# A change to a kernel

A Trainium2 kernel in Tile for eight cores. Each change is traced through the code before it is run; then its result is given, and at the end why.

## The inputs

From the reference program:

~~~python
kernel_name = 'mk_adaln_ffn_d1_seqx_r8_b09360'
~~~

The reference program's inputs, by name, type and shape, before any split over the cores:

~~~text
x: bfloat16 [4, 256, 256]
cond_1024: bfloat16 [4, 128]
L0_cond_W3: bfloat16 [128, 256]
L0_cond_b3: bfloat16 [256]
L0_cond_W2: bfloat16 [256, 256]
L0_cond_b2: bfloat16 [256]
L0_ffn_ln_w: bfloat16 [256]
L0_ffn_ff_ln_w: bfloat16 [256]
L0_ffn_wq: bfloat16 [256, 2048]
L0_ffn_wk: bfloat16 [256, 512]
L0_ffn_wv: bfloat16 [256, 512]
L0_ffn_wo: bfloat16 [2048, 256]
L0_ffn_wg: bfloat16 [256, 16]
L0_ffn_w1: bfloat16 [16, 256, 256]
L0_ffn_w3: bfloat16 [16, 256, 256]
L0_ffn_w2: bfloat16 [16, 256, 256]
~~~

## The kernel

This version passes the check below. Lines that stand in the diff are not repeated here, as marked.

~~~python
from contextlib import ExitStack
import ml_dtypes
import numpy as np
import concourse.bass as bass
import concourse.tile as tile
from concourse import mybir
F32 = mybir.dt.float32
BF = mybir.dt.bfloat16
ACT = mybir.ActivationFunctionType
ALU = mybir.AluOpType
AX = mybir.AxisListType
NEG = -1.0e30
PAD = -3.0e38
EPS = 1e-05
def input_shard_spec():
# ... lines 16 to 67 stand in the diff
        nc.scalar.dma_start(rows[:, 2, :], row("L0_cond_b2"))
# ... lines 69 to 77 stand in the diff
        wv = cp.tile([128, 2, 512], BF, name="wv")
        nc.sync.dma_start(wv[:], ins["L0_ffn_wv"][:, :].rearrange("(k p) n -> p k n", p=128))
        for b in range(1, 4):
            nc.sync.dma_start(wq[b][:], wqv[b])
        nc.sync.dma_start(rows[:, 4, :], row("L0_ffn_ff_ln_w"))
        wo = cp.tile([128, 16, 256], BF, name="wo")
# ... lines 84 to 92 stand in the diff
                wm[key, q] = cp.tile([128, 4, 2, 256], BF, name=f"{key}_{q}")
                for k in range(2):
                    nc.sync.dma_start(
# ... lines 96 to 142 stand in the diff
                nc.tensor.matmul(pbs[:, m : m + 1], lhsT=w2c[:, k, 128 * m : 128 * m + 128], rhs=s2[:, k : k + 1], start=(k == 0), stop=False)
            nc.tensor.matmul(pbs[:, m : m + 1], lhsT=rows[:, 2, 128 * m : 128 * m + 128], rhs=one1, start=False, stop=True)
            nc.tensor.matmul(pbs[:, 2 + m : 3 + m], lhsT=rows[:, 3, 128 * m : 128 * m + 128], rhs=one1, start=True, stop=True)
        bcol = cp.tile([128, 4], F32, name="bcol")
        nc.vector.tensor_copy(bcol[:], pbs[:])
        cT = cp.tile([128, 2, 256], BF, name="cT")
        hT = cp.tile([128, 2, 256], BF, name="hT")
        sq = cp.tile([128, 2, 256], BF, name="sq")
        for m in range(2):
            pct = bank("a", [128, 256])
            for k in range(2):
                nc.tensor.matmul(pct[:], lhsT=w2s[:, k, 128 * m : 128 * m + 128], rhs=xT[:, k, :], start=(k == 0), stop=(k == 1))
            if m == 0:
# ... lines 156 to 189 stand in the diff
            ku = wp.tile([128, 2, n, 64], BF, name="ku")
# ... lines 191 to 271 stand in the diff
                    else:
                        nc.tensor.matmul(po[0:64, j, :], lhsT=p0[:, 0:64], rhs=v0, start=False, stop=True)
                        nc.tensor.matmul(po[64:128, j, :], lhsT=p0[:, 64:128], rhs=v0, start=False, stop=False)
                        nc.tensor.matmul(po[64:128, j, :], lhsT=p0[:, 128:192], rhs=v1, start=False, stop=True)
                rs = wp.tile([128, 4], F32, name="rs")
                nc.vector.reciprocal(rs[:], po[:, :, 64])
# ... lines 278 to 310 stand in the diff
            nc.tensor.matmul(pco[:], lhsT=s2[:, k : k + 1].broadcast_to([128, 128]), rhs=w2c[:, k, :], start=False, stop=False)
        nc.tensor.matmul(pco[:], lhsT=ones[0:1, 0:128], rhs=rows[:, 2, :], start=False, stop=True)
        c_own = cp.tile([128, 256], F32, name="c_own")
        nc.scalar.activation(c_own[:], pco[:], ACT.Relu)
        pf = bank("a", [128, 2])
        for k in range(2):
            nc.tensor.matmul(pf[:, k : k + 1], lhsT=rows[:, 4, 128 * k : 128 * k + 128], rhs=one1, start=True, stop=True)
        ffw = cp.tile([128, 2], F32, name="ffw")
        nc.vector.tensor_copy(ffw[:], pf[:])
# ... lines 320 to 330 stand in the diff
        stage_av(3)
        stage_wo(3)
        x2 = cp.tile([128, 256], F32, name="x2")
        nc.vector.tensor_tensor(x2[:], px2[:], c_own[:], ALU.add)
        junk = cp.tile([128, 256], BF, name="junk")
        ss2 = cp.tile([128, 1], F32, name="ss2")
        nc.vector.scalar_tensor_tensor(junk[:], x2[:], 1.0, x2[:], ALU.mult, ALU.mult, accum_out=ss2[:])
        ms2 = cp.tile([128, 1], F32, name="ms2")
        nc.vector.tensor_scalar(ms2[:], ss2[:], 1.0 / 256.0, EPS, ALU.mult, ALU.add)
        ri2 = cp.tile([128, 1], F32, name="ri2")
        nc.gpsimd.tensor_tensor(ri2[:], ms2[:], nhalf[:, 0:1], ALU.pow)
        h2 = cp.tile([128, 256], BF, name="h2")
# ... lines 343 to 349 stand in the diff
        xx = cp.tile([128, 256], F32, name="xx")
        nc.gpsimd.tensor_tensor(xx[:], x2[:], x_own[:], ALU.add)
        plg = bank("o", [128, 16])
        for k in range(2):
            nc.tensor.matmul(plg[:], lhsT=h2T[:, k, :], rhs=wg[:, k, :], start=(k == 0), stop=(k == 1))
        nc.vector.tensor_copy(lg[:, 0:16], plg[:])
        top = cp.tile([128, 8], F32, name="top")
        nc.vector.max(top[:], lg[:, 0:16])
        nm = cp.tile([128, 1], F32, name="nm")
        nc.vector.tensor_scalar(nm[:], top[:, 0:1], -1.0, None, ALU.mult)
        ge = cp.tile([128, 16], F32, name="ge")
        i_exp = nc.scalar.activation(ge[:], lg[:, 0:16], ACT.Exp, bias=nm[:])
        nc.vector.tensor_copy(t8[:, 0:4], top[:, 0:4])
        zap = cp.tile([128, 32], F32, name="zap")
        nc.vector.match_replace(zap[:], t8[:], lg[:], 3.0e38)
        sel = cp.tile([128, 16], F32, name="sel")
        nc.vector.tensor_tensor(sel[:], zap[:, 0:16], lg[:, 0:16], ALU.not_equal)
        gs = cp.tile([128, 16], F32, name="gs")
        gsum = cp.tile([128, 1], F32, name="gsum")
        nc.vector.scalar_tensor_tensor(gs[:], ge[:], 1.0, sel[:], ALU.mult, ALU.mult, accum_out=gsum[:])
        gr = cp.tile([128, 1], F32, name="gr")
        nc.vector.reciprocal(gr[:], gsum[:])
        gate = cp.tile([128, 16], BF, name="gate")
        nc.vector.tensor_scalar(gate[:], gs[:], gr[:], None, ALU.mult)
        gbc = cp.tile([128, 16, 128], BF, name="gbc")
# ... lines 375 to 383 stand in the diff
            pp = {"w1": bank(tg, [128, 4, 128]), "w3": bank(tg, [128, 4, 128])}
            for key in ("w1", "w3"):
                for i in range(4):
# ... lines 387 to 424 stand in the diff
~~~

## The check

Each version is built for the chip and then run in the instruction-level simulator with its race detector on. The run must end, and the outputs must be finite and agree with the reference within bounds. A version can fail by a data race, a semaphore race, a deadlock, NaN or inf, wrong values, a read of memory that it has not written, or a refusal by the build. The simulator fills memory that was never written with NaN and refuses most reads of bytes that still belong to an earlier tile. Tile gives a tile its slot at its first write; tiles of one tag take their slots in the order in which the code first writes them, while other ready work may be reordered; a deadlock over slots is found when the kernel is built. The race detector takes semaphore waits and drains, with what follows from them, as order. Queue order serves between TensorE's matmuls and transposes, except in the row-tile case below; on another engine it does not order a compute instruction's write after an earlier compute instruction's read, whatever the distance. It also counts as data races, when nothing orders them, two engines on one PSUM bank and 32-partition quadrant, reads included; two matmuls from different row tiles of one tiling mode into one bank and quadrant; and two Pool instructions in which different Q7 cores both read or both write the same 16 partitions, the cores being counted from each operand's start partition. A wait on an engine's compute instruction covers its earlier compute instructions. Most reads of SBUF or PSUM bytes last written under another tensor's name are refused, padding included.

## Change 1, to the kernel above

~~~diff
--- before.py
+++ after.py
@@ -16,52 +16,47 @@
     ab = ("core_a", "core_b")
     return {"x": (ab, None, None), "cond_1024": (ab, None)}
 def _own(par):
-    return np.concatenate([np.arange(64 * s, 64 * s + 64) for s in (par, 3 - par)])
+    return np.concatenate([np.arange(64 * s, 64 * s + 64) for s in (par, 2 + par)])
 def _rope():
     half = 32
     inv = (1.0 / 150000.0 ** (np.arange(half, dtype=np.float32) / np.float32(half))).astype(np.float32)
     ang = np.arange(256, dtype=np.float32)[:, None] * inv[None, :]
-    return np.cos(ang).astype(np.float32), np.sin(ang).astype(np.float32)
+    cos, sin = np.cos(ang).astype(np.float32), np.sin(ang).astype(np.float32)
+    return np.concatenate([cos, cos], 1), np.concatenate([-sin, sin], 1)
 def _const_core():
     cos, sin = _rope()
     res = []
     for par in range(2):
         own = _own(par)
-        qt = np.concatenate([cos[own].T, cos[own].T, sin[own].T, sin[own].T], 0) / 8.0
         m = np.where(np.arange(256)[None, :] <= own[:, None], 0.0, NEG).astype(np.float32)
-        dup = np.concatenate([m[64:128, 128:256], m[64:128, 128:256]], 0)
-        res.append(np.concatenate([qt, m, dup], 1))
+        near = np.concatenate([m[0:64, 0:128]] * 2, 0)
+        far = np.concatenate([m[64:128, 128:256]] * 2, 0)
+        res.append(np.concatenate([cos[own] / 8.0, sin[own] / 8.0, m, near, far], 1))
     return np.concatenate(res, 0).astype(ml_dtypes.bfloat16)
 def _const_all():
-    cos, sin = _rope()
-    kt = np.zeros((128, 2, 2, 64), np.float32)
-    for t in range(2):
-        c, s = cos[128 * t : 128 * t + 128], sin[128 * t : 128 * t + 128]
-        kt[:, 0, t] = np.concatenate([c, c], 1)
-        kt[:, 1, t] = np.concatenate([-s, s], 1)
-    return np.concatenate([np.eye(128), kt.reshape(128, 256)], 1).astype(ml_dtypes.bfloat16)
+    tabs = [t[128 * i : 128 * i + 128] for t in _rope() for i in range(2)]
+    return np.concatenate(tabs, 1).astype(ml_dtypes.bfloat16)
 def kernel(tc: tile.TileContext, ins: dict, outs: list) -> None:
     nc = tc.nc
     out = outs[0]
     x = ins["x"]
     cc_dram = nc.inline_tensor(_const_core(), name="cc_tab")
     ca_dram = nc.inline_tensor(_const_all(), name="ca_tab")
+    nosync = mybir.DependencyInfo(mybir.DependencyClass.NoSync, mybir.DependencyReason.DATA)
     with ExitStack() as es:
         cp = es.enter_context(tc.sbuf_pool(name="cp", bufs=1))
         wp = es.enter_context(tc.sbuf_pool(name="wp", bufs=2))
         ps = es.enter_context(tc.psum_pool(name="ps", bufs=1))
         def bank(tag, shape, dt=F32, name=None):
-            return ps.tile(shape, dt, name=name or "t_" + tag, tag=tag, bufs={"a": 4, "b": 2, "o": 1, "y": 1}[tag])
+            return ps.tile(shape, dt, name=name or "t_" + tag, tag=tag, bufs={"a": 4, "b": 2, "o": 2}[tag])
         def row(key):
             return ins[key][:].rearrange("(o n) -> o n", o=1)
         x_sb = cp.tile([128, 2, 256], BF, name="x_sb")
         nc.sync.dma_start(x_sb[:], x[0, :, :].rearrange("(t p) n -> p t n", p=128))
         rows = cp.tile([1, 5, 256], BF, name="rows")
         nc.scalar.dma_start(rows[:, 0, 0:128], ins["cond_1024"][:, :])
-        ca = cp.tile([128, 384], BF, name="ca")
-        nc.sync.dma_start(ca[:], ca_dram[:, :])
         w3c = cp.tile([128, 256], BF, name="w3c")
-        nc.scalar.dma_start(w3c[:], ins["L0_cond_W3"][:, :])
+        nc.sync.dma_start(w3c[:], ins["L0_cond_W3"][:, :])
         nc.scalar.dma_start(rows[:, 1, :], row("L0_cond_b3"))
         w2c = cp.tile([128, 2, 256], BF, name="w2c")
         nc.sync.dma_start(w2c[:], ins["L0_cond_W2"][:, :].rearrange("(k p) n -> p k n", p=128))
@@ -69,9 +64,8 @@
         nc.scalar.dma_start(rows[:, 3, :], row("L0_ffn_ln_w"))
         wk = cp.tile([128, 2, 512], BF, name="wk")
         nc.sync.dma_start(wk[:], ins["L0_ffn_wk"][:, :].rearrange("(k p) n -> p k n", p=128))
-        pid = nc.gpsimd.partition_id()
-        cc = cp.tile([128, 512], BF, name="cc")
-        nc.gpsimd.dma_start(cc[:], cc_dram[bass.ds((pid % 2) * 128, 128), :])
+        ca = cp.tile([128, 256], BF, name="ca")
+        nc.sync.dma_start(ca[:], ca_dram[:, :])
         wq = [cp.tile([128, 2, 512], BF, name=f"wq{b}") for b in range(4)]
         wqv = ins["L0_ffn_wq"][:, :].rearrange("(k p) (b n) -> b p k n", p=128, b=4)
         nc.sync.dma_start(wq[0][:], wqv[0])
@@ -84,9 +78,16 @@
         nc.sync.dma_start(wo[:], ins["L0_ffn_wo"][:, :].rearrange("(k p) n -> p k n", p=128))
         wg = cp.tile([128, 2, 16], BF, name="wg")
         nc.sync.dma_start(wg[:], ins["L0_ffn_wg"][:, :].rearrange("(k p) n -> p k n", p=128))
+        ident = cp.tile([128, 128], BF, name="ident")
+        nc.gpsimd.memset(ident[:], 0.0)
+        nc.gpsimd.affine_select(ident[:], ident[:], pattern=[[-1, 128]], compare_op=ALU.not_equal, fill=1.0, base=0, channel_multiplier=1)
+        gpar = nc.gpsimd.partition_id() % 2
+        cc = cp.tile([128, 640], BF, name="cc")
+        nc.gpsimd.dma_start(cc[:], cc_dram[bass.ds(gpar * 128, 128), :])
+        shift = cp.tile([128, 128], BF, name="shift")
+        nc.gpsimd.memset(shift[:], 0.0)
+        nc.gpsimd.affine_select(shift[:], shift[:], pattern=[[-1, 128]], compare_op=ALU.not_equal, fill=1.0, base=-64, channel_multiplier=1)
         x_own = cp.tile([128, 256], BF, name="x_own")
-        nc.gpsimd.dma_start(x_own[0:64], x[0, bass.ds((pid % 2) * 64, 64), :])
-        nc.gpsimd.dma_start(x_own[64:128], x[0, bass.ds(192 - (pid % 2) * 64, 64), :])
         wm = {}
         for q in range(4):
             for key in ("w1", "w3", "w2"):
@@ -96,47 +97,44 @@
                         wm[key, q][:, :, k, :],
                         ins["L0_ffn_" + key][4 * q : 4 * q + 4, 128 * k : 128 * k + 128, :].rearrange("e p n -> p e n"),
                     )
-        ones = cp.tile([128, 128], BF, name="ones")
+        ones = cp.tile([128, 512], BF, name="ones")
         nc.vector.memset(ones[:], 1.0)
-        nhalf = cp.tile([128, 2], F32, name="nhalf")
+        nhalf = cp.tile([128, 3], F32, name="nhalf")
         nc.vector.memset(nhalf[:], -0.5)
         v_sb = cp.tile([128, 2, 8, 65], BF, name="v_sb")
-        nc.gpsimd.memset(v_sb[:, :, :, 64:65], 1.0)
+        nc.vector.memset(v_sb[:, :, :, 64:65], 1.0)
         lg = cp.tile([128, 32], F32, name="lg")
-        nc.gpsimd.memset(lg[:], PAD)
+        nc.vector.memset(lg[:], PAD)
         t8 = cp.tile([128, 8], F32, name="t8")
-        nc.gpsimd.memset(t8[:], PAD)
+        nc.vector.memset(t8[:], PAD)
         one1 = ones[0:1, 0:1]
-        ident = ca[:, 0:128]
-        identf = cp.tile([128, 128], F32, name="identf")
-        nc.gpsimd.tensor_copy(identf[:], ident)
-        qtab, mask, mdup = cc[:, 0:128], cc[:, 128:384], cc[:, 384:512]
+        mask, near, far = cc[:, 128:384], cc[:, 384:512], cc[:, 512:640]
         vpar = nc.vector.partition_id() % 2
         pc = bank("o", [128, 1])
         nc.tensor.matmul(pc[:], lhsT=rows[:, 0, 0:128], rhs=one1, start=True, stop=True)
         condT = cp.tile([128, 1], BF, name="condT")
         nc.vector.tensor_copy(condT[:], pc[:])
+        pxt = bank("a", [128, 2, 256], BF)
+        for k in range(2):
+            for t in range(2):
+                nc.tensor.transpose(pxt[:, k, 128 * t : 128 * t + 128], x_sb[:, t, 128 * k : 128 * k + 128], ident[:])
+        xT = cp.tile([128, 2, 256], BF, name="xT")
+        nc.scalar.copy(xT[:], pxt[:])
+        pvs = bank("a", [128, 2])
+        for k in range(2):
+            for t in range(2):
+                nc.tensor.matmul(pvs[:, k : k + 1], lhsT=x_sb[:, t, 128 * k : 128 * k + 128], rhs=ones[:, 0:1], start=(t == 0), stop=(t == 1))
         pq = bank("o", [128, 2])
         for k in range(2):
             nc.tensor.matmul(pq[:, k : k + 1], lhsT=w3c[:, 128 * k : 128 * k + 128], rhs=condT[:], start=True, stop=False)
             nc.tensor.matmul(pq[:, k : k + 1], lhsT=rows[:, 1, 128 * k : 128 * k + 128], rhs=one1, start=False, stop=True)
         qe = cp.tile([128, 2], F32, name="qe")
         nc.vector.tensor_scalar(qe[:], pq[:], 0.0, None, ALU.max)
-        w2s = cp.tile([128, 2, 256], BF, name="w2s")
-        for k in range(2):
-            nc.vector.tensor_scalar(w2s[:, k, :], w2c[:, k, :], qe[:, k : k + 1], 256.0, ALU.mult, ALU.mult)
-        pxt = bank("a", [128, 2, 256], BF)
-        for k in range(2):
-            for t in range(2):
-                nc.tensor.transpose(pxt[:, k, 128 * t : 128 * t + 128], x_sb[:, t, 128 * k : 128 * k + 128], ident)
-        pvs = bank("a", [128, 2])
-        for k in range(2):
-            for t in range(2):
-                nc.tensor.matmul(pvs[:, k : k + 1], lhsT=x_sb[:, t, 128 * k : 128 * k + 128], rhs=ones[:, 0:1], start=(t == 0), stop=(t == 1))
-        xT = cp.tile([128, 2, 256], BF, name="xT")
-        nc.scalar.copy(xT[:], pxt[:])
         s2 = cp.tile([128, 2], BF, name="s2")
         nc.vector.tensor_tensor(s2[:], pvs[:], qe[:], ALU.mult)
+        w2s = cp.tile([128, 2, 256], BF, name="w2s")
+        for k in range(2):
+            nc.vector.tensor_scalar(w2s[:, k, :], w2c[:, k, :], qe[:, k : k + 1], 256.0, ALU.mult, ALU.mult)
         pbs = bank("o", [128, 4])
         for m in range(2):
             for k in range(2):
@@ -156,34 +154,33 @@
                 nc.scalar.activation(cT[:, m, :], pct[:], ACT.Relu, bias=bcol[:, m : m + 1])
             else:
                 nc.vector.tensor_scalar(cT[:, m, :], pct[:], bcol[:, m : m + 1], 0.0, ALU.add, ALU.max)
+        nc.vector.tensor_tensor(sq[:], cT[:], cT[:], ALU.mult)
+        for m in range(2):
             nc.vector.tensor_scalar(hT[:, m, :], cT[:, m, :], bcol[:, 2 + m : 3 + m], None, ALU.mult)
-            nc.vector.tensor_tensor(sq[:, m, :], cT[:, m, :], cT[:, m, :], ALU.mult)
-        pss = bank("o", [128, 2])
-        for t in range(2):
-            for k in range(2):
-                nc.tensor.matmul(pss[:, t : t + 1], lhsT=sq[:, k, 128 * t : 128 * t + 128], rhs=ones[:, 0:1], start=(k == 0), stop=(k == 1))
-        ms = cp.tile([128, 2], F32, name="ms")
+        sqo = cp.tile([128, 2, 128], BF, name="sqo")
+        hTo = cp.tile([128, 2, 128], BF, name="hTo")
+        for s in range(2):
+            nc.gpsimd.tensor_copy(sqo[:, :, 64 * s : 64 * s + 64], sq[:, :, bass.ds(128 * s + gpar * 64, 64)])
+        for s in range(2):
+            nc.vector.tensor_copy(hTo[:, :, 64 * s : 64 * s + 64], hT[:, :, bass.ds(128 * s + vpar * 64, 64)])
+        pss = bank("o", [128, 3])
+        for t in range(3):
+            for k in range(2):
+                lhs = sq[:, k, 128 * t : 128 * t + 128] if t < 2 else sqo[:, k, :]
+                nc.tensor.matmul(pss[:, t : t + 1], lhsT=lhs, rhs=ones[:, 0:1], start=(k == 0), stop=(k == 1))
+        ms = cp.tile([128, 3], F32, name="ms")
         nc.vector.tensor_scalar(ms[:], pss[:], 1.0 / 256.0, EPS, ALU.mult, ALU.add)
-        rinv = cp.tile([128, 2], F32, name="rinv")
+        rinv = cp.tile([128, 3], F32, name="rinv")
         nc.gpsimd.tensor_tensor(rinv[:], ms[:], nhalf[:], ALU.pow)
-        hTo = cp.tile([128, 2, 128], BF, name="hTo")
-        nc.vector.tensor_copy(hTo[:, :, 0:64], hT[:, :, bass.ds(vpar * 64, 64)])
-        nc.vector.tensor_copy(hTo[:, :, 64:128], hT[:, :, bass.ds(192 - vpar * 64, 64)])
-        prr = bank("o", [128, 256])
-        for t in range(2):
-            nc.tensor.matmul(prr[:, 128 * t : 128 * t + 128], lhsT=rinv[:, t : t + 1].broadcast_to([128, 128]), rhs=identf[:], start=True, stop=True)
-        tq = cp.tile([128, 128], BF, name="tq")
-        nc.vector.tensor_tensor(tq[:, 0:64], qtab[:, 0:64], prr[:, bass.ds(vpar * 64, 64)], ALU.mult)
-        nc.vector.tensor_tensor(tq[:, 64:128], qtab[:, 64:128], prr[:, bass.ds(192 - vpar * 64, 64)], ALU.mult)
         kb = cp.tile([128, 2, 8, 64], BF, name="kb")
         for t in range(2):
             pk = bank("a", [128, 8, 64])
             for k in range(2):
                 nc.tensor.matmul(pk[:], lhsT=hT[:, k, 128 * t : 128 * t + 128], rhs=wk[:, k, :], start=(k == 0), stop=(k == 1))
             nc.scalar.activation(kb[:, t], pk[:], ACT.Copy, scale=rinv[:, t : t + 1])
-        kk = cp.tile([128, 2, 8, 128], BF, name="kk")
+        kk = cp.tile([128, 2, 8, 2, 64], BF, name="kk")
         kT = [cp.tile([128, 2, 256], BF, name=f"kT{b}") for b in range(4)]
-        ktab = ca[:, 128:384].rearrange("p (c t d) -> p c t d", c=2, t=2)
+        ktab = ca[:].rearrange("p (c t d) -> p c t d", c=2, t=2)
         def rope_k(g0, n):
             gs = slice(g0, g0 + n)
             kc = wp.tile([128, 2, n, 64], BF, name="kc")
@@ -191,81 +188,92 @@
             nc.vector.tensor_tensor(kc[:], kb[:, :, gs, :], ktab[:, 0, :, None, :].broadcast_to([128, 2, n, 64]), ALU.mult)
             nc.vector.tensor_tensor(ku[:, :, :, 0:32], kb[:, :, gs, 32:64], ktab[:, 1, :, None, 0:32].broadcast_to([128, 2, n, 32]), ALU.mult)
             nc.vector.tensor_tensor(ku[:, :, :, 32:64], kb[:, :, gs, 0:32], ktab[:, 1, :, None, 32:64].broadcast_to([128, 2, n, 32]), ALU.mult)
-            nc.vector.tensor_tensor(kk[:, :, gs, 0:64], kc[:], ku[:], ALU.add)
-            nc.vector.tensor_copy(kk[:, :, gs, 64:96], kk[:, :, gs, 32:64])
-            nc.vector.tensor_scalar(kk[:, :, gs, 96:128], kk[:, :, gs, 0:32], -1.0, None, ALU.mult)
+            for t in range(2):
+                nc.vector.tensor_tensor(kk[:, t, gs, 0, :], kc[:, t], ku[:, t], ALU.add)
+            nc.gpsimd.tensor_copy(kk[:, :, gs, 1, :], kk[:, :, gs, 0, :])
             for b in range(g0 // 2, (g0 + n) // 2):
                 pkt = bank("o", [128, 2, 256], BF)
                 for j in range(2):
                     for t in range(2):
-                        nc.tensor.transpose(pkt[:, j, 128 * t : 128 * t + 128], kk[:, t, 2 * b + j, :], ident)
+                        nc.tensor.transpose(pkt[:, j, 128 * t : 128 * t + 128], kk[:, t, 2 * b + j].rearrange("p c d -> p (c d)"), ident[:])
                 nc.scalar.copy(kT[b][:], pkt[:])
-        wqd = [cp.tile([128, 2, 8, 2, 64], BF, name=f"wqd{b}") for b in range(4)]
-        q_sb = [cp.tile([128, 8, 128], BF, name=f"q_sb{b}") for b in range(4)]
+        q_sb = [cp.tile([128, 4, 128], BF, name=f"q_sb{b}") for b in range(4)]
         lm = {}
         pT = {}
         oT = [cp.tile([128, 4, 128], BF, name=f"oT{b}") for b in range(4)]
-        def dup_q(b):
-            for hh in range(2):
-                nc.vector.tensor_copy(wqd[b][:, :, :, hh, :], wq[b][:].rearrange("p k (h d) -> p k h d", d=64))
         def stage_q(b):
-            for g in range(2):
-                pqh = bank("a", [128, 4, 128])
-                for j in range(4):
-                    for k in range(2):
-                        nc.tensor.matmul(
-                            pqh[:, j, :], lhsT=wqd[b][:, k, 4 * g + j].rearrange("p c d -> p (c d)"),
-                            rhs=hTo[:, k, :], start=(k == 0), stop=(k == 1),
-                        )
-                qf = wp.tile([128, 4, 128], BF, name="qf")
-                nc.scalar.copy(qf[:], pqh[:])
-                nc.vector.tensor_tensor(q_sb[b][:, 4 * g : 4 * g + 4, :], qf[:], tq[:, None, :].broadcast_to([128, 4, 128]), ALU.mult)
+            pqh = bank("a", [128, 8, 64])
+            for k in range(2):
+                nc.tensor.matmul(pqh[:], lhsT=hTo[:, k, :], rhs=wq[b][:, k, :], start=(k == 0), stop=(k == 1))
+            qf = wp.tile([128, 8, 64], BF, name="qf")
+            nc.scalar.activation(qf[:], pqh[:], ACT.Copy, scale=rinv[:, 2:3])
+            qc = wp.tile([128, 8, 64], BF, name="qc")
+            qu = wp.tile([128, 8, 64], BF, name="qu")
+            qr = wp.tile([128, 8, 64], BF, name="qr")
+            nc.gpsimd.tensor_tensor(qc[:], qf[:], cc[:, None, 0:64].broadcast_to([128, 8, 64]), ALU.mult)
+            nc.vector.tensor_tensor(qu[:, :, 0:32], qf[:, :, 32:64], cc[:, None, 64:96].broadcast_to([128, 8, 32]), ALU.mult)
+            nc.vector.tensor_tensor(qu[:, :, 32:64], qf[:, :, 0:32], cc[:, None, 96:128].broadcast_to([128, 8, 32]), ALU.mult)
+            nc.vector.tensor_tensor(qr[:], qc[:], qu[:], ALU.add)
+            pqt = bank("o", [128, 4, 128], BF)
+            for c in range(4):
+                nc.tensor.transpose(pqt[:, c, :], qr[:, 2 * c : 2 * c + 2, :], ident[:])
+            nc.scalar.copy(q_sb[b][:], pqt[:])
+        def halves(i):
+            return slice(64 * i, 64 * i + 64)
         def stage_max(b):
-            mx = wp.tile([128, 8], F32, name="mx")
+            mx = wp.tile([128, 2, 4], F32, name="mx")
             m1 = wp.tile([128, 4], F32, name="m1")
+            p1 = [bank("a", [128, 4, 128]) for _ in range(2)]
+            for i, sel in ((0, ident), (1, shift)):
+                nc.tensor.matmul(p1[i][:], lhsT=sel[halves(i), :], rhs=near[halves(i), None, :].broadcast_to([64, 4, 128]), start=True, stop=False)
+            for c in range(4):
+                for i in range(2):
+                    nc.tensor.matmul(p1[i][:, c, :], lhsT=q_sb[b][halves(i), c, :], rhs=kT[b][halves(i), c // 2, 0:128], start=False, stop=(c == 3))
             p1b = bank("a", [128, 4, 128])
-            nc.tensor.matmul(p1b[:], lhsT=ident, rhs=mdup[:, None, :].broadcast_to([128, 4, 128]), start=True, stop=False)
-            for j in range(4):
-                for s in range(2):
-                    nc.tensor.matmul(
-                        p1b[64 * s : 64 * s + 64, j, :], lhsT=q_sb[b][:, 2 * j + s, 64:128],
-                        rhs=kT[b][:, j // 2, 128:256], start=False, stop=(j == 3),
-                    )
+            nc.tensor.matmul(p1b[:], lhsT=ident[:], rhs=far[:, None, :].broadcast_to([128, 4, 128]), start=True, stop=False)
+            for c in range(4):
+                for i in range(2):
+                    nc.tensor.matmul(p1b[halves(i), c, :], lhsT=q_sb[b][halves(i), c, 64:128], rhs=kT[b][halves(i), c // 2, 128:256], start=False, stop=(c == 3))
+            for i in range(2):
+                nc.vector.tensor_reduce(mx[:, i, :], p1[i][:], axis=AX.X, op=ALU.max)
             nc.vector.tensor_reduce(m1[:], p1b[:], axis=AX.X, op=ALU.max)
-            for g in range(2):
-                p1a = bank("a", [128, 4, 128])
-                nc.tensor.matmul(p1a[:], lhsT=ident, rhs=mask[:, None, 0:128].broadcast_to([128, 4, 128]), start=True, stop=False)
-                for j in range(4):
-                    nc.tensor.matmul(p1a[:, j, :], lhsT=q_sb[b][:, 4 * g + j, :], rhs=kT[b][:, g, 0:128], start=False, stop=(j == 3))
-                nc.vector.tensor_reduce(mx[:, 4 * g : 4 * g + 4], p1a[:], axis=AX.X, op=ALU.max)
             m1s = wp.tile([128, 4], F32, name="m1s")
             nc.vector.tensor_copy(m1s[64:128, :], m1[0:64, :])
-            nc.vector.tensor_tensor(mx[64:128, 0::2], mx[64:128, 0::2], m1s[64:128, :], ALU.max)
-            nc.vector.tensor_tensor(mx[64:128, 1::2], mx[64:128, 1::2], m1[64:128, :], ALU.max)
-            lm[b] = wp.tile([128, 8, 256], BF, name="lm")
-            for j in range(8):
-                nc.vector.tensor_scalar(lm[b][:, j, :], mask, mx[:, j : j + 1], None, ALU.subtract)
+            nc.vector.tensor_tensor(mx[64:128, 1, :], mx[64:128, 1, :], m1[64:128, :], ALU.max)
+            nc.vector.tensor_tensor(mx[64:128, 0, :], mx[64:128, 0, :], m1s[64:128, :], ALU.max)
+            nmx = wp.tile([128, 2, 4], F32, name="nmx")
+            nc.vector.tensor_scalar(nmx[:], mx[:], -1.0, None, ALU.mult)
+            lm[b] = wp.tile([128, 2, 4, 256], BF, name="lm")
+            for c in range(4):
+                for i in range(2):
+                    if (c, i) in ((2, 1), (3, 0), (3, 1)):
+                        nc.scalar.activation(lm[b][:, i, c, :], mask, ACT.Identity, bias=nmx[:, i, c : c + 1])
+                    else:
+                        nc.vector.tensor_scalar(lm[b][:, i, c, :], mask, mx[:, i, c : c + 1], None, ALU.subtract)
         def stage_exp(b):
-            pT[b] = wp.tile([128, 8, 192], BF, name="pT")
+            pT[b] = wp.tile([128, 2, 4, 192], BF, name="pT")
+            p2 = [bank("b", [128, 4, 128]) for _ in range(2)]
             for g in range(2):
-                p2a = bank("b", [128, 4, 128])
-                nc.tensor.matmul(p2a[:], lhsT=kT[b][:, g, 0:128], rhs=q_sb[b][:, 4 * g : 4 * g + 4, :], start=True, stop=False)
-                for j in range(4):
-                    nc.tensor.matmul(p2a[:, j, :], lhsT=lm[b][:, 4 * g + j, 0:128], rhs=ident, start=False, stop=(j == 3))
-                nc.scalar.activation(pT[b][:, 4 * g : 4 * g + 4, 0:128], p2a[:], ACT.Exp)
-            p2b = bank("b", [128, 8, 64])
-            for g in range(2):
-                nc.tensor.matmul(p2b[:, 4 * g : 4 * g + 4, :], lhsT=kT[b][:, g, 128:256], rhs=q_sb[b][:, 4 * g : 4 * g + 4, 64:128], start=True, stop=False)
-                for j in range(4):
-                    nc.tensor.matmul(p2b[:, 4 * g + j, :], lhsT=lm[b][64:128, 4 * g + j, 128:256], rhs=ident[64:128, 64:128], start=False, stop=(j == 3))
-            nc.scalar.activation(pT[b][:, :, 128:192], p2b[:], ACT.Exp)
+                for i in range(2):
+                    nc.tensor.matmul(p2[i][:, 2 * g : 2 * g + 2, :], lhsT=kT[b][halves(i), g, 0:128], rhs=q_sb[b][halves(i), 2 * g : 2 * g + 2, :], start=(g == 0), stop=False)
+            for i in range(2):
+                for c in range(4):
+                    nc.tensor.matmul(p2[i][:, c, :], lhsT=lm[b][:, i, c, 0:128], rhs=ident[:], start=False, stop=(c == 3))
+                nc.scalar.activation(pT[b][:, i, :, 0:128], p2[i][:], ACT.Exp)
+            p2b = bank("b", [128, 2, 4, 64])
+            for i in range(2):
+                for g in range(2):
+                    nc.tensor.matmul(p2b[:, i, 2 * g : 2 * g + 2, :], lhsT=kT[b][halves(i), g, 128:256], rhs=q_sb[b][halves(i), 2 * g : 2 * g + 2, 64:128], start=(i == 0 and g == 0), stop=False)
+                for c in range(4):
+                    nc.tensor.matmul(p2b[:, i, c, :], lhsT=lm[b][:, i, c, 128:256], rhs=ident[:, 64:128], start=False, stop=(i == 1 and c == 3))
+            nc.scalar.activation(pT[b][:, :, :, 128:192], p2b[:], ACT.Exp)
         def stage_av(b):
             o_sb = wp.tile([128, 8, 64], BF, name="o_sb")
             for g in range(2):
                 po = bank("o", [128, 4, 65])
                 v0, v1 = v_sb[:, 0, 2 * b + g, :], v_sb[:, 1, 2 * b + g, :]
                 for j in range(4):
-                    p0 = pT[b][:, 4 * g + j, :]
+                    p0 = pT[b][:, j % 2, 2 * g + j // 2, :]
                     if j < 3:
                         nc.tensor.matmul(po[:, j, :], lhsT=p0[:, 0:128], rhs=v0, start=(j == 0), stop=False)
                         nc.tensor.matmul(po[64:128, j, :], lhsT=p0[:, 128:192], rhs=v1, start=False, stop=False)
@@ -278,33 +286,31 @@
                 nc.vector.tensor_tensor(o_sb[:, 4 * g : 4 * g + 4, :], po[:, :, 0:64], rs[:, :, None].broadcast_to([128, 4, 64]), ALU.mult)
             pot = bank("o", [128, 4, 128], BF)
             for c in range(4):
-                nc.tensor.transpose(pot[:, c, :], o_sb[:, 2 * c : 2 * c + 2, :], ident)
+                nc.tensor.transpose(pot[:, c, :], o_sb[:, 2 * c : 2 * c + 2, :], ident[:])
             nc.scalar.copy(oT[b][:], pot[:])
-        dup_q(0)
+        rope_k(0, 4)
         stage_q(0)
-        rope_k(0, 4)
+        stage_max(0)
         for t in range(2):
             pv = bank("b", [128, 8, 64])
             for k in range(2):
                 nc.tensor.matmul(pv[:], lhsT=hT[:, k, 128 * t : 128 * t + 128], rhs=wv[:, k, :], start=(k == 0), stop=(k == 1))
             nc.scalar.activation(v_sb[:, t, :, 0:64], pv[:], ACT.Copy, scale=rinv[:, t : t + 1])
-        stage_max(0)
-        dup_q(1)
         stage_q(1)
         rope_k(4, 4)
         stage_exp(0)
         stage_max(1)
-        dup_q(2)
         stage_q(2)
         stage_av(0)
         stage_exp(1)
         stage_max(2)
-        dup_q(3)
         stage_q(3)
         stage_av(1)
+        for s in range(2):
+            nc.gpsimd.dma_start(x_own[64 * s : 64 * s + 64], x[0, bass.ds(128 * s + gpar * 64, 64), :])
         xTo = cp.tile([128, 2, 128], BF, name="xTo")
-        nc.vector.tensor_copy(xTo[:, :, 0:64], xT[:, :, bass.ds(vpar * 64, 64)])
-        nc.vector.tensor_copy(xTo[:, :, 64:128], xT[:, :, bass.ds(192 - vpar * 64, 64)])
+        for s in range(2):
+            nc.gpsimd.tensor_copy(xTo[:, :, 64 * s : 64 * s + 64], xT[:, :, bass.ds(128 * s + gpar * 64, 64)])
         pco = bank("a", [128, 256])
         for k in range(2):
             nc.tensor.matmul(pco[:], lhsT=xTo[:, k, :], rhs=w2s[:, k, :], start=(k == 0), stop=False)
@@ -320,11 +326,11 @@
         stage_exp(2)
         stage_max(3)
         stage_av(2)
-        px2 = bank("y", [128, 256])
+        stage_exp(3)
+        px2 = bank("a", [128, 256])
         def stage_wo(b):
             for c in range(4):
                 nc.tensor.matmul(px2[:], lhsT=oT[b][:, c, :], rhs=wo[:, 4 * b + c, :], start=(b == 0 and c == 0), stop=(b == 3 and c == 3))
-        stage_exp(3)
         stage_wo(0)
         stage_wo(1)
         stage_wo(2)
@@ -343,7 +349,7 @@
         nc.vector.tensor_scalar(h2[:], x2[:], ri2[:], None, ALU.mult)
         ph2 = bank("o", [128, 2, 128], BF)
         for k in range(2):
-            nc.tensor.transpose(ph2[:, k, :], h2[:, 128 * k : 128 * k + 128], ident)
+            nc.tensor.transpose(ph2[:, k, :], h2[:, 128 * k : 128 * k + 128], ident[:])
         h2T = cp.tile([128, 2, 128], BF, name="h2T")
         nc.vector.tensor_scalar(h2T[:, 0, :], ph2[:, 0, :], ffw[:, 0:1], None, ALU.mult)
         nc.scalar.activation(h2T[:, 1, :], ph2[:, 1, :], ACT.Copy, scale=ffw[:, 1:2])
@@ -375,9 +381,8 @@
         def gates(q):
             pg = bank("o", [128, 4, 128])
             for j in range(4):
-                nc.tensor.matmul(pg[:, j, :], lhsT=gate[:, 4 * q + j : 4 * q + j + 1].broadcast_to([128, 128]), rhs=ident, start=True, stop=True)
-            nc.vector.tensor_copy(gbc[:, 4 * q : 4 * q + 4, :], pg[:])
-        py = bank("y", [128, 256])
+                nc.tensor.matmul(pg[:, j, :], lhsT=gate[:, 4 * q + j : 4 * q + j + 1].broadcast_to([128, 128]), rhs=ident[:], start=True, stop=True)
+            nc.scalar.copy(gbc[:, 4 * q : 4 * q + 4, :], pg[:])
         aT = {}
         def up(q):
             tg = ("a", "a", "b")[q % 3]
@@ -387,38 +392,47 @@
                     e, hc = 2 * q + i // 2, i % 2
                     for k in range(2):
                         nc.tensor.matmul(pp[key][:, i, :], lhsT=wm[key, e // 4][:, e % 4, k, 128 * hc : 128 * hc + 128], rhs=h2T[:, k, :], start=(k == 0), stop=(k == 1))
-            si = wp.tile([128, 2, 2, 128], BF, name="si", bufs=3)
-            i_silu = nc.scalar.activation(si[:], pp["w1"][:].rearrange("p (e c) t -> p e c t", e=2), ACT.Silu)
+            si = wp.tile([128, 4, 128], BF, name="si", bufs=3)
+            i_silu = nc.scalar.activation(si[:], pp["w1"][:], ACT.Silu)
             if q == 0:
-                tc.add_manual_dep(i_silu.ins, i_exp.ins.name, mybir.DependencyInfo(mybir.DependencyClass.NoSync, mybir.DependencyReason.DATA), reason="one table switch")
-            sg = wp.tile([128, 2, 2, 128], BF, name="sg", bufs=3)
-            nc.gpsimd.tensor_tensor(sg[:], si[:], gbc[:, 2 * q : 2 * q + 2, None, :].broadcast_to([128, 2, 2, 128]), ALU.mult)
-            aT[q] = wp.tile([128, 4, 128], BF, name="aT", bufs=3)
-            nc.vector.tensor_tensor(aT[q][:], pp["w3"][:], sg[:].rearrange("p e c t -> p (e c) t"), ALU.mult)
-        def down(q):
+                tc.add_manual_dep(i_silu.ins, i_exp.ins.name, nosync, reason="one table switch")
+            sg = wp.tile([128, 4, 128], BF, name="sg", bufs=4)
+            nc.vector.tensor_tensor(sg[:], pp["w3"][:], si[:], ALU.mult)
+            aT[q] = wp.tile([128, 2, 2, 128], BF, name="aT", bufs=8)
+            nc.gpsimd.tensor_tensor(aT[q][:], sg[:].rearrange("p (e c) t -> p e c t", e=2), gbc[:, 2 * q : 2 * q + 2, None, :].broadcast_to([128, 2, 2, 128]), ALU.mult)
+        py = bank("o", [128, 256])
+        def down(q, half):
+            cs = slice(128 * half, 128 * half + 128)
             for i in range(4):
                 e = 2 * q + i // 2
-                nc.tensor.matmul(py[:], lhsT=aT[q][:, i, :], rhs=wm["w2", e // 4][:, e % 4, i % 2, :], start=(q == 0 and i == 0), stop=(q == 7 and i == 3))
+                nc.tensor.matmul(py[:, cs], lhsT=aT[q][:, i // 2, i % 2, :], rhs=wm["w2", e // 4][:, e % 4, i % 2, cs], start=(q == 0 and i == 0), stop=(q == 7 and i == 3))
         for q in range(8):
             if q % 2 == 0:
                 gates(q // 2)
             up(q)
-            if q >= 2:
-                down(q - 2)
-        down(6)
-        down(7)
-        mine = cp.tile([128, 256], BF, name="mine")
-        nc.vector.tensor_tensor(mine[:], py[:], xx[:], ALU.add)
-        every = cp.tile([128, 8, 256], BF, name="every")
-        with tc.collective(replica_groups=[list(range(8))], shared_outs=[every[:]], sems=1) as cg:
-            (recv,) = cg.sems
-            cg.remote_dma_broadcast_einops(every[:], mine[:], remote_sem=recv, repeat="R p f -> S p R f")
-            cg.wait_inc(recv, 16, acquire=[every[:]])
-        for pr in range(2):
+            if q >= 3:
+                down(q - 3, 0)
+        for q in (5, 6, 7):
+            down(q, 0)
+        every = [cp.tile([128, 8, 128], BF, name=f"every{h}") for h in range(2)]
+        mine = [cp.tile([128, 128], BF, name=f"mine{h}") for h in range(2)]
+        nc.vector.tensor_tensor(mine[0][:], py[:, 0:128], xx[:, 0:128], ALU.add)
+        py1 = bank("o", [128, 256])
+        py_first = py
+        py = py1
+        for q in range(8):
+            down(q, 1)
+        nc.vector.tensor_tensor(mine[1][:], py1[:, 128:256], xx[:, 128:256], ALU.add)
+        with tc.collective(replica_groups=[list(range(8))], shared_outs=[every[0][:], every[1][:]], sems=2) as cg:
+            for h in range(2):
+                cg.remote_dma_broadcast_einops(every[h][:], mine[h][:], remote_sem=cg.sems[h], repeat="R p f -> S p R f")
+            for h in range(2):
+                cg.wait_inc(cg.sems[h], 16, acquire=[every[h][:]])
+        for h in range(2):
             for s in range(2):
-                st = pr if s == 0 else 3 - pr
-                eng = nc.sync if s == 0 else nc.scalar
-                eng.dma_start(
-                    out=out[:, 64 * st : 64 * st + 64, :].rearrange("b p n -> p b n"),
-                    in_=every[64 * s : 64 * s + 64, pr::2, :],
-                )
+                for r in range(2):
+                    eng = nc.sync if r == 0 else nc.scalar
+                    eng.dma_start(
+                        out=out[:, 128 * s + 64 * r : 128 * s + 64 * r + 64, 128 * h : 128 * h + 128].rearrange("b p n -> p b n"),
+                        in_=every[h][64 * s : 64 * s + 64, r::2, :],
+                    )
~~~

### Trace

1. The hunks in order.
- Constants: `_own` becomes blocks `par` and `2 + par`; `_rope` returns 64-wide tables; `cc_tab` becomes [256, 640], `ca_tab` [128, 256].
- PSUM tags: "a" 4, "b" 2, "o" 2, and "y" is gone. Load queues move; `ident` and `shift` are built on Pool.
- Memsets move to VectorE; `nhalf`, `ms`, `rinv`, `pss` grow to 3 columns; `sqo` is new.
- `kk` becomes a plain duplicate; `stage_q` computes with tokens on partitions and transposes.
- `stage_max` and `stage_exp` use 64-row contractions through `halves(i)`; `pT` and `lm` are [128, 2, 4, ...].
- `xTo` and `x_own` move; `px2` goes to tag "a".
- FFN: the gate is multiplied on Pool, `aT` has 8 slots, `down(q, half)` writes `py`, then `py1`.
- Collective: two buffers, two semaphores; eight output DMAs.

2. Constants. For par=1 the tokens are 64..127 and 192..255. `np.concatenate([cos[own] / 8.0, sin[own] / 8.0, m, near, far], 1)` has widths 64+64+256+128+128 = 640, which matches `cc`. The slices 128:384, 384:512 and 512:640 land on mask, near and far. `_const_all` yields cos0, cos1, sin0, sin1, which is the `(c t d)` order of `ktab`.
Dynamic reads use `128 * s + vpar * 64` and the same with `gpar`: 64 and 192 for par=1. All agree with `_own`.

3. `ident` and `shift`. The select value is p - j for `ident` and p - j - 64 for `shift`; where it is not zero the stored 0 stays, else 1 is filled. So `shift[64+j, j] = 1` for j below 64. Both are memset in full before the in-place select, and Tile orders the two. All operands start at partition 0, so each Q7 core stays on its own 16 partitions.

4. Norm. `sqo` is filled for columns 0:64 and 64:128 from `sq` before the t=2 matmuls. `pss[:, t : t + 1]` starts at k=0 for each t; the start of column 1 clears bits of a column already complete, so no sum is lost. `nhalf` [128, 3] matches `ms`. The Pool instructions here read SBUF only. Their dynamic offsets use `gpar`, from `nc.gpsimd.partition_id()`, while the VectorE copies use `vpar`.

5. Rope and q. `qu` low half is qf[32:64] times cc[64:96] (-sin), high half is qf[0:32] times cc[96:128] (sin); together with `qc` this is the same rotation as `rope_k`, scaled by 1/8. `rinv[:, 2:3]` is the norm of the own tokens. The transpose of `qr[:, 2 * c : 2 * c + 2, :]` puts head 2c+i on partition half i. `kk[..., 0, :]` is written by VectorE, `kk[..., 1, :]` by Pool, before the transposes, so `kT` holds the same key in both halves. kv group for head 2c+i is c // 2, as indexed.

6. `stage_max`. Do the half contractions put two row tiles in one bank and quadrant? `p1[i]` receives only operands from `halves(i)`: the mask matmul and four score matmuls. Each bank has one row tile. Mask: `ident[0:64, :]` gives near[j] to rows 0..63 and zero to 64..127; `shift[64:128, :]` does the same from partitions 64..127. Rows 64..127 are tokens at or above 128, so zero is right for keys 0..127.
`p1b` starts with a full 128-row matmul; then i=0 writes partitions 0:64 and i=1 writes 64:128. Those are different quadrants. No conflict.

7. The maxima. `m1[0:64]` belongs to i=0 and is copied to `m1s[64:128]`; only that written half is read. Both inputs of each max start at partition 64. `lm` for (2,1), (3,0), (3,1) comes from ScalarE as mask + nmx, otherwise mask - mx; the three plus five cases cover all eight planes. `nmx` is written whole before use.

8. `stage_exp`, `p2[i]`. At g=0 `start` clears the bank's bits and writes c 0..1; g=1 has no start, finds clear bits and overwrites c 2..3; then the four `lm` matmuls add. The Trainium skill's PSUM page states this: without first_mm a matmul overwrites where the bit is clear and adds where it is set. Row tile i alone reaches `p2[i]`, besides full-height matmuls.

9. `stage_exp`, `p2b`. Here i=0 (row tile at 0) and i=1 (row tile at 64) write all partitions of one bank. Is this a race across row tiles? The order is: two matmuls from rows 0:64, four with `lhsT=lm[b][:, i, c, 128:256]` over all 128 rows, then two from rows 64:128. The full-height matmuls occupy both row groups and are a different tiling mode; queue order holds from the first pair to them, and from them to the second pair. The chain orders the two row tiles. The loops were split so that the i=1 pair follows the c loop, unlike `p2`, where the two halves go to two banks.
Could the ready i=1 pair move ahead of the `lm` matmuls? They write one PSUM tile in one bank, and Tile's bank-level dependencies keep their queue order. The single `start` at (0, 0) and overwrite on clear bits for i=1 give right sums. This stays the riskiest access.

10. `stage_av`. Head 4g+j reads `pT[b][:, j % 2, 2 * g + j // 2, :]`: i = j % 2 and c = 2g + j // 2, so 2c+i = 4g+j. Columns 128:192 were written from `p2b`.

11. Slots. "a"+"b"+"o" is 4+2+2 = 8 banks. `stage_max` holds three "a". The third "b" of `stage_exp`, `p2b`, waits for the Exp of `p2[0]`, whose matmuls all precede it on PE. `px2` first writes after `stage_max(3)`; until `x2` reads it no printed line takes another "a".
Tag "o" in the FFN: pg0 and pg1 take the two slots, `py` is first written at q=3 in pg0's slot after its copy, pg2 and pg3 follow in the other, then `py1` after pg3's copy. No cycle. `lm` and `pT` with two slots: `lm[2]` is written after `stage_exp(0)` in the code.

12. FFN. `sg` takes one PSUM input, `pp["w3"]`, and SBUF `si`; the Pool product reads SBUF only. `aT` keeps all eight q alive in 8 slots for the second pass. `down(q, 0)` runs q=0..4 in the loop and 5, 6, 7 after, and `stop` falls on q=7, i=3. `py = py1` rebinds the variable that `down` closes over, so half 1 writes `py1[:, 128:256]`, the part that `mine[1]` reads. `mine[0]` reads another bank meanwhile. The removed `wqd` tiles freed 4 × 4096 bytes per partition, more than the added 6 KiB or so for `aT` and `sg` slots and the few small tiles.

13. Collective. Each `every[h]` has its own semaphore and one broadcast per core, so each keeps the count of 16 that one broadcast had. Separate semaphores keep one broadcast's increments from meeting the other's wait. Both waits acquire their buffers before the output DMAs. The DMA for (h, s, r) takes rank parity r, partition block s and rows 128s+64r, which is `_own`; the eight regions are disjoint and cover 256 × 256.

14. Weighing. No step found a fault. The nearest was `p2b`, closed by the full-height matmuls `lhsT=lm[b][:, i, c, 128:256]` between the two row tiles. A smaller remainder is the two-semaphore collective, whose builder rules are not printed. The forecast is that the version passes.

Verdict before the run: it passes the check (chance of passing: 82 in 100).

### Result

The version failed with a data race.

~~~text
concourse.bass_interp.WorkerRaceCondition: Worker process crashed during simulation: 1 (exit code 1), 2 (exit code 1), 3 (exit code 1), 4 (exit code 1), 5 (exit code 1), 6 (exit code 1), 7 (exit code 1), 8 (exit code 1)
Worker 1 raised bass_rust.PsumBankConflict: PSUM bank conflict (core 0): PE WRITE(t_b_431) and the earlier PE WRITE(t_b_431) both use PSUM bank 6, partitions 0-31, and nothing orders them: the earlier instruction is PE instruction #250 and engine PE is only synchronized with PE instructions through #240. PSUM collision: two Tensor Engine matmuls from different row tiles (stationary operands at SBUF partitions 0 and 64, tiling mode 64x128) write the same PSUM bank quadrant (partitions 0-127 and 0-127) without ordering. The PE array runs different row tiles of one tiling mode concurrently; on tr [cut]
Prior Instruction I-433 :  PE Matmult out=[dt.float32@t_b_431_set+128:[[512, 128], [1, 128]]] in=[dt.bfloat16@q_sb0_280_set+320:[[512, 64], [128, 2], [1, 64]], dt.bfloat16@kT0_276_set+384:[[512, 64], [1, 128]]] start_tensor_calc=False stop_tensor_calc=False tile_size=(64, 128) tile_position=(0, 0) ldweights=False  layer=timed_kernel
Current Instruction I-438 :  PE Matmult out=[dt.float32@t_b_431_set+256:[[512, 128], [1, 128]]] in=[dt.bfloat16@q_sb0_280_set+32832:[[512, 64], [128, 2], [1, 64]], dt.bfloat16@kT0_276_set+32896:[[512, 64], [1, 128]]] start_tensor_calc=False stop_tensor_calc=False tile_size=(64, 128) tile_position=(64, 0) ldweights=False  layer=timed_kernel
Prior Instruction Traceback:
File "kernel.py", line 301, in kernel
stage_exp(0)
File "kernel.py", line 266, in stage_exp
nc.tensor.matmul(p2b[:, i, 2 * g : 2 * g + 2, :], lhsT=kT[b][halves(i), g, 128:256], rhs=q_sb[b][halves(i), 2 * g : 2 * g + 2, 64:128], start=(i == 0 and g == 0), stop=False)
~~~

## Trying a fix

Step 9 cleared this access wrongly. In `stage_exp(0)`, the prior I-433 (PE #250) is i=0, g=1: stationary operand at partition 0, output offset +128. I-438 is i=1, g=0: stationary operand at partition 64, offset +256. Both write `p2b` (t_b_431), bank 6, in tiling mode 64x128. The four `lm` matmuls, I-434 to I-437, lie between them but supply no wait; PE is synchronized only through #240. The message's text is cut after that. The change set this off with `halves(i)` contractions into one `p2b`. A repair can be a bank per row tile, or a real wait or an explicit drain between the two pairs. `p2` already has a bank per half, and tag "b" has two slots, so `p2b` can do the same. `p1[i]` likewise has one row tile per bank, and the halves of `p1b` write different quadrants.

~~~diff
--- before.py
+++ after.py
@@ -261,11 +261,11 @@
                     nc.tensor.matmul(p2[i][:, c, :], lhsT=lm[b][:, i, c, 0:128], rhs=ident[:], start=False, stop=(c == 3))
                 nc.scalar.activation(pT[b][:, i, :, 0:128], p2[i][:], ACT.Exp)
-            p2b = bank("b", [128, 2, 4, 64])
             for i in range(2):
+                p2b = bank("b", [128, 4, 64])
                 for g in range(2):
-                    nc.tensor.matmul(p2b[:, i, 2 * g : 2 * g + 2, :], lhsT=kT[b][halves(i), g, 128:256], rhs=q_sb[b][halves(i), 2 * g : 2 * g + 2, 64:128], start=(i == 0 and g == 0), stop=False)
+                    nc.tensor.matmul(p2b[:, 2 * g : 2 * g + 2, :], lhsT=kT[b][halves(i), g, 128:256], rhs=q_sb[b][halves(i), 2 * g : 2 * g + 2, 64:128], start=(g == 0), stop=False)
                 for c in range(4):
-                    nc.tensor.matmul(p2b[:, i, c, :], lhsT=lm[b][:, i, c, 128:256], rhs=ident[:, 64:128], start=False, stop=(i == 1 and c == 3))
-            nc.scalar.activation(pT[b][:, :, :, 128:192], p2b[:], ACT.Exp)
+                    nc.tensor.matmul(p2b[:, c, :], lhsT=lm[b][:, i, c, 128:256], rhs=ident[:, 64:128], start=False, stop=(c == 3))
+                nc.scalar.activation(pT[b][:, i, :, 128:192], p2b[:], ACT.Exp)
         def stage_av(b):
             o_sb = wp.tile([128, 8, 64], BF, name="o_sb")
~~~

Each half now fills its own bank with one row tile, its own `start`, and its own Exp. The tiles wait for the Exps of `p2[0]` and `p2[1]`, which need no later tile, so tag "b" forms no cycle and PSUM stays at eight banks. A slot reused by the other row tile passes through an Exp wait. The remaining risk is a later fault, in the FFN or the two-semaphore collective, that the early stop hid. Chance of passing: 84 in 100.

The patched version passed the check.

The run confirms that a bank for each half in `stage_exp` is enough for the check; the patched version was not run on a chip. The patch cures the fault, since no `p2b` tile now receives both row tiles. It gives up the single Exp over both halves. `p2b` now takes both "b" slots in turn, so the next tile of that tag waits for an Exp of `p2b`. No other printed place needs mending.

## Why change 1 failed

The deciding rule is in the message and the stated check: two row tiles of one tiling mode need real order on a shared bank and quadrant, and queue order does not serve. Disjoint columns do not help.

Before the change the score matmuls of `stage_exp` used all 128 rows, and the only 64-row operands into `p2b`, `lm[b][64:128, ...]`, all began at partition 64. That left one 64-row tile in the bank.

On the chip, the Trainium skill's PSUM page reports error 1004 or wrong sums for unsynchronised writes from different row tiles, and the skill says elsewhere that matmuls start and complete in program order. The printed runs are of the simulator and do not show whether the full-height matmuls between the two pairs would keep them apart. Harm here is therefore unsettled.

The trace in hindsight. Step 9 found the exact pair and then closed it with "The chain orders the two row tiles." That assumed that queue order passes through an intervening instruction. The check excepts row tiles from queue order, and the full-height matmuls between them, which carry no wait, did not restore it. "Tile's bank-level dependencies keep their queue order" added only more queue order: between two matmuls that write one PSUM tile, as here, Tile itself adds nothing beyond it. The contrast with `p2`, one bank per i, was in view and should have kept the question open.

Step 12 is loose: `qc`, `qu` and `qr` add 3 × 2 × 1024 bytes, so they are not a few small tiles. The 16 KiB from `wqd` and the 4 KiB from the halved `q_sb` still cover the growth.

To carry over. When a contraction is split into row tiles, list for each PSUM bank and quadrant the start partitions of the stationary operands of each tiling mode; two different ones in one mode need a PSUM tile each, or a real wait or an explicit drain between them, and a full-height matmul queued between them did not count as order here.
